# A change to a kernel

A Trainium2 kernel in raw Bass. Each change is traced through the code before it is run; then its result is given, and at the end why.

## The inputs

From the reference program:

~~~python
kernel_name = 'mk_hybrid_d1_jaxref_r8_fc9cd8'
~~~

The reference program's inputs, by name, type and shape:

~~~text
L0_attn_a_x: float32 [1, 1024, 256]
L0_attn_a_wq: float32 [2048, 256]
L0_attn_a_wk: float32 [512, 256]
L0_attn_a_wv: float32 [512, 256]
L0_attn_a_wo: float32 [256, 2048]
L0_attn_b_in_proj_w: float32 [1156, 256]
L0_attn_b_conv_w: float32 [640, 4]
L0_attn_b_conv_b: float32 [640]
L0_attn_b_dt_bias: float32 [4]
L0_attn_b_A_log: float32 [4]
L0_attn_b_D: float32 [4]
L0_attn_b_norm_w: float32 [512]
L0_attn_b_out_proj_w: float32 [256, 512]
L0_ffn_gate_w: float32 [8, 256]
L0_ffn_w_up: float32 [704, 256]
L0_ffn_w_gate: float32 [704, 256]
L0_ffn_w_down: float32 [256, 704]
L0_ffn_up_A: float32 [8, 16, 256]
L0_ffn_up_B: float32 [8, 704, 16]
L0_ffn_gate_A: float32 [8, 16, 256]
L0_ffn_gate_B: float32 [8, 704, 16]
L0_ffn_down_A: float32 [8, 16, 704]
L0_ffn_down_B: float32 [8, 256, 16]
~~~

## The kernel

This version passes the check below. Parts that the changes do not touch are left out, as marked.

~~~python
from contextlib import ExitStack
import numpy as np
import concourse.bass as bass
from concourse import mybir
F32 = mybir.dt.float32
F32R = mybir.dt.float32r
BF16 = mybir.dt.bfloat16
U16 = mybir.dt.uint16
U32 = mybir.dt.uint32
ALU = mybir.AluOpType
ACT = mybir.ActivationFunctionType
AX = mybir.AxisListType
P = 128
T = 1024
NT = T // P
D = 256
KB = D // P
HALF = T // 2
HT = NT // 2
# ... lines 20 to 43 left out
HB = -(-HID // P)
HIDP = HB * P
REST = HID % P
# ... lines 47 to 49 left out
INNER, NH, STATE, CONV = 512, 4, 64, 4
# ... lines 51 to 77 left out
def build(nc, ins, out, phases=4):
    ctx = ExitStack()
    with ctx:
# ... lines 81 to 122 left out
        PS = ctx.enter_context(nc.psum_tensor("psum", [P, 8, 512], F32))
        def bank(i):
            return PS[:, i, :]
# ... lines 126 to 139 left out
        s_cf, s_cb, s_par, s_out = sem("const_f32_in"), sem("const_bf16_in"), sem("params_in"), sem("out_stored")
# ... lines 141 to 144 left out
        def layer_norm(x_ready, xt_free, banks, banks_free):
            turn = ln_turns.pop(0)
            def xn(t):
                h, i = divmod(t, HT)
                return xn_in_xT[:, i // KB, i % KB, HALF * h:HALF * h + D]
            def need(e, name, n):
                e.wait_ge(LN[name], turn * LN_EVENTS[name] + n)
            def stats_dve(e, *tiles):
                for t in tiles:
                    x_ready(e, t)
# ... lines 155 to 158 left out
            def veps_dve(e, h):
                need(e, "aggr", HT * (h + 1))
                e.tensor_scalar(veps[:, HT * h:HT * h + HT], mv[:, HT * h:HT * h + HT, 1], LN_EPS, None,
                                ALU.add).then_inc(LN["veps"], 1)
            def rstd_pool(e, h):
                e.wait_ge(s_init, 1)
                need(e, "veps", h + 1)
                seg = slice(HT * h, HT * h + HT)
                e.tensor_tensor(rstd[:, seg], veps[:, seg], minus_half[:, seg], ALU.pow).then_inc(LN["rstd"], 1)
            def norm_dve(e, h):
                xt_free(e, h)
                need(e, "rstd", h + 1)
                for t in range(HT * h, HT * h + HT):
                    e.tensor_scalar(xn(t), x[:, t, :], mv[:, t, 0:1], rstd[:, t:t + 1],
                                    ALU.subtract, ALU.mult).then_inc(LN["xn"], 1)
            def tr_pe(e, h):
                banks_free(e, h)
                for i in range(HT):
                    need(e, "xn", HT * h + i + 1)
                    for k in range(KB):
                        m = e.transpose(bank(banks[h][k])[:, i * P:(i + 1) * P],
                                        xn(HT * h + i)[:, k * P:(k + 1) * P], ident)
                m.then_inc(LN["tr"], 1)
            def hi_act(e, h):
                need(e, "tr", h + 1)
                for k in range(KB):
                    e.activation(xT[:, HI, k, HALF * h:HALF * h + HALF], bank(banks[h][k]),
                                 ACT.Copy).then_inc(LN["hi"], 1)
            def lo_dve(e, h):
                for k in range(KB):
                    need(e, "hi", 2 * h + k + 1)
                    seg = slice(HALF * h, HALF * h + HALF)
                    e.tensor_tensor(xT[:, LO, k, seg], bank(banks[h][k]), f32(xT[:, HI, k, seg]),
# ... lines 192 to 199 left out
        def early(phase, stage, e, *args):
            if stage in phase["next"]:
                phase["next"][stage](e, *args)
        def attention():
# ... lines 204 to 223 left out
            s_q, s_qt, s_mask = sem("q_mm"), sem("q_ev"), sem("masked")
# ... lines 225 to 228 left out
            ln = layer_norm(lambda e, t: e.wait_ge(s_x[t // HT], 16), lambda e, h: None, ((0, 1), (2, 3)),
# ... lines 230 to 314 left out
            def pe(e):
# ... lines 316 to 424 left out
                for i in range(STEPS):
# ... lines 426 to 429 left out
                    if i == NU + 2:
                        early(phase, "tr0", e)
# ... lines 432 to 437 left out
                    if i == NU + 3:
                        early(phase, "logits0", e)
                    if i == NU + 4:
                        early(phase, "logits_tr0", e)
                early(phase, "lora_a0", e)
                early(phase, "base_x0", e)
            def act(e):
# ... lines 445 to 464 left out
                def exps(u, some=None):
# ... lines 466 to 468 left out
                    rows, parts, p = probs(u)
                    for n in range(parts) if some is None else some:
                        m = e.activation(p[:, n, :], p[:, n, :], ACT.Exp, bias=NEGM[0:rows, u % 4, n:n + 1],
                                         accum_out=DEN[0:rows, u % 4, n:n + 1])
# ... lines 473 to 502 left out
                for i in range(STEPS):
# ... lines 504 to 513 left out
                    if i == NU + 2:
                        early(phase, "hi0", e)
            def dve(e):
# ... lines 517 to 519 left out
                ln["stats"](e, *range(HT))
                ln["veps"](e, 0)
                ln["norm"](e, 0)
                ln["stats"](e, *range(HT, NT))
# ... lines 524 to 536 left out
                def recip(u):
                    rows, parts, p = probs(u)
# ... lines 539 to 541 left out
                    e.tensor_scalar(DENG[0:rows, u % 4, 0:parts], DEN[0:rows, u % 4, 0:parts], 1e-9, None,
                                    ALU.max).then_inc(s_dg, 1)
                    e.wait_ge(s_dg, u + 1)
                    e.reciprocal(RDEN[0:rows, u % 4, 0:parts], DENG[0:rows, u % 4, 0:parts]).then_inc(s_rd, 1)
                def row_max(u):
                    g, j = units[u]
                    rows, parts, masked = probs(u)
# ... lines 549 to 556 left out
                    e.tensor_tensor(masked, bank(u % 2)[0:rows, 0:n].rearrange("p (n k) -> p n k", n=parts),
                                    (cb[0:rows, B_M0:B_M1] if j == 0 else cb[0:rows, B_M1:B_END])
                                    .rearrange("p (n k) -> p n k", n=parts), ALU.add).then_inc(s_mask, 1)
# ... lines 560 to 562 left out
                    e.tensor_reduce(NEGM[0:rows, u % 4, 0:parts], masked, AX.X, ALU.max, negate=True).then_inc(s_max, 1)
# ... lines 564 to 584 left out
                def add(n):
                    e.wait_ge(s_y, n + 1)
                    if n >= NT:
                        e.wait_ge(s_add, n - NT + 1)
                    e.tensor_tensor(x[:, n % NT, :], bank(7)[:, 0:D], x[:, n % NT, :], ALU.add).then_inc(s_add, 1)
                for i in range(STEPS):
# ... lines 591 to 598 left out
                    if i == NU + 1:
                        early(phase, "norm0", e)
                    if i in y_tile:
                        add(y_tile[i])
                        if y_tile[i] >= (KV - 1) * NT:
                            early(phase, "stats", e, y_tile[i] % NT)
                    for step, stage in ((NU, "veps0"), (NU + 2, "lo0"), (NU + 3, "logits_copy0"), (NU + 4, "split0")):
                        if i == step:
                            early(phase, stage, e)
            def pool(e):
# ... lines 609 to 617 left out
                def normalise(u):
                    rows, parts, p = probs(u)
                    e.wait_ge(s_rd, u + 1)
                    r = RDEN[0:rows, u % 4, 0:parts]
# ... lines 622 to 626 left out
                    z = pz[0:rows, u % 3]
# ... lines 628 to 647 left out
                early(phase, "rstd0", e)
            def x_ready(e, t):
# ... lines 650 to 657 left out
            phase.update(sync=sync, pe=pe, act=act, dve=dve, pool=pool, x_ready=x_ready, queries_done=queries_done,
# ... lines 659 to 671 left out
        F_EVENTS = dict(lg=2, lgt=2, lgr=2, lgc=2, m8=NT, ix=NT, ixf=2, hot=4, top_dve=7, top_pe=4, ex=SLOTS,
                        wb=4, wbc=4, u=4, uhi=4, ulo=4, mk=4, mk0=2, mk1=2, mk2=2, um=16,
                        da=4, dd0=4, dd=4, dh=4, dl=4, y=4, add=4)
# ... lines 675 to 677 left out
        FS = {n: sem(f"ffn_{n}") for n in F_EVENTS}
        TOP_DVE = {n: i + 1 for i, n in enumerate(("mt", "gm", "dg", "nmc", "rs", "wt", "wlo"))}
        TOP_PE = {n: i + 1 for i, n in enumerate(("mtT", "nm", "sum", "wT"))}
        def ffn(tag, first, before):
# ... lines 682 to 700 left out
            wr_rhs = at(f"{tag}_weight_rows_rhs", [P, 2, HT, P], F32R, A_W + 20480)
# ... lines 702 to 707 left out
            turn = 0 if first else 1
            N = 2 * HB
            def need(e, name, n):
                e.wait_ge(FS[name], turn * F_EVENTS[name] + n)
            ln = layer_norm(before["x_ready"], before["xt_free"], ((before["spare"], 0), (6, 7)),
# ... lines 713 to 738 left out
            def sync(e):
                if not first:
# ... lines 741 to 757 left out
            def logits_tr(e, h):
                need(e, "lgt", h + 1)
                for i in range(HT):
# ... lines 761 to 763 left out
            def top(e, h):
                seg = slice(32 * h, 32 * h + 32)
                need(e, "lgr", h + 1)
                e.tensor_reduce(lg[:, seg].rearrange("p (t n) -> p t n", t=HT),
                                bank((1, 6)[h])[:, 0:HT * GW_K].rearrange("p (t w n) -> p t n w", t=HT, w=2),
                                AX.X, ALU.add).then_inc(FS["lgc"], 1)
                need(e, "lgc", h + 1)
                for t in range(HT * h, HT * h + HT):
                    e.max(m8[:, t, :], lg[:, 8 * t:8 * t + 8]).then_inc(FS["m8"], 1)
                need(e, "m8", HT * (h + 1))
                if h:
                    e.tensor_reduce(MT, m8[:, :, 0:2].rearrange("p t k -> p k t"), AX.X, ALU.max).then_inc(FS["top_dve"], 1)
            def top_index(e, h):
                seg = slice(32 * h, 32 * h + 32)
                for t in range(HT * h, HT * h + HT):
                    e.max_index(idx[:, 8 * t:8 * t + 8], m8[:, t, :], lg[:, 8 * t:8 * t + 8]).then_inc(FS["ix"], 1)
                need(e, "ix", HT * (h + 1))
                e.tensor_copy(lg[:, seg], idx[:, seg]).then_inc(FS["ixf"], 1)
            def lora_a(e, h, parts=(0, 1)):
                if h == 0:
                    weights(e, [0])
                    before["banks_free2"](e)
                else:
                    need(e, "mk0", 1)
                    need(e, "mk1", 1)
                for which in parts:
                    for k in range(KB):
                        m = three(e, bank(4 + which), lambda w: upA(which, w, k),
                                  lambda w: xT[:, w, k, half(h)], k == 0, k == KB - 1)
                    m.then_inc(FS["u"], 1)
            MASK_BANK = ((4, 5), (3, 3))
            LORA_COLS = (slice(0, HALF // 2), slice(HALF // 2, HALF))
            MASK_STEP = HB - 2
            ORDER = list(range(HB)) + [0, 1, 2, HB - 1] + list(range(3, HB - 1))
            PACKED = [i for i in range(N) if ORDER[i] == HB - 1]
            assert len(ORDER) == N and PACKED[0] == MASK_STEP + 1
            def masks(e, h, s):
                need(e, "hot", 2 * h + s + 1)
                if h == 0:
                    need(e, "ulo", 2)
                elif s == 0:
                    need(e, "t1", MASK_STEP)
                else:
                    need(e, "mk0", 2)
                for t in range(HT):
                    m = e.matmul(bank(MASK_BANK[h][s])[:, t * P:(t + 1) * P], hot[:, s, HT * h + t, :], identb,
                                 start=True, stop=True)
                m.then_inc(FS["mk"], 1)
            def to_bank(i, which):
                return bank(i % 2 if i in PACKED else 2 * which + i % 2)
            def base_x(e, i, parts=(0, 1)):
                h, b = i // HB, ORDER[i]
                weights(e, [1 + b])
                if i == 0:
                    before["banks_free2"](e)
                if i == 1:
# ... lines 820 to 834 left out
            def pe(e):
# ... lines 836 to 871 left out
                e.transpose(bank(7)[:, 2 * P:3 * P], w_rep, ident).then_inc(FS["top_pe"], 1)
                base_lora(e, 1)
                second(0)
                weigh(0)
                def down(i):
                    h, b = i // HB, ORDER[i]
                    opens, closes = i % HB == 0, i % HB == HB - 1
                    if i == 0:
                        need(e, "wbc", 4)
                        need(e, "ulo", 4)
                    if h == 1 and opens:
                        need(e, "dd0", 2)
                    for s in range(SLOTS):
                        need(e, "chl", 2 * i + s + 1)
                        if i in PACKED:
                            if s == 0:
                                e.wait_ge(s_fwx, 1)
                            need(e, "cx", 2 * h + s + 1)
                            for w in (HI, LO):
                                m = e.matmul(bank(6 + s), blk(HI, b, FB_DA, ER), ch_hl[:, i % 2, s, w, :],
                                             start=False, stop=closes and w == LO)
                        else:
                            m = three(e, bank(6 + s), lambda w: blk(w, b, FB_DA, ER),
# ... lines 895 to 906 stand in the diff
                                             mix_hl[:, i % 2, w, t * P:(t + 1) * P], blk(HI, b, FB_DN, D),
                                             start=False, stop=False, skip_group_check=True)
                            continue
                        m = three(e, bank(4 + t // 2)[:, (t % 2) * D:(t % 2 + 1) * D],
                                  lambda w: mix_hl[:, i % 2, w, t * P:(t + 1) * P],
                                  lambda w: blk(w, b, FB_DN, D),
                                  opens and t % 2 == 0, False, skip_group_check=True)
                    m.then_inc(FS["d"], 1)
                def lora_down(h):
                    weights(e, [NPIECE - 1])
                    for t in range(HT):
                        if t % 2 == 0:
                            need(e, "dl", 2 * h + t // 2 + 1)
                        m = three(e, bank(4 + t // 2)[:, (t % 2) * D:(t % 2 + 1) * D],
                                  lambda w: d_hl[:, w, t * P:(t + 1) * P], lambda w: w_hl[:, w, F_DB:F_DB + D],
                                  False, True, skip_group_check=True)
                        if t % 2:
                            m.then_inc(FS["y"], 1)
                for i in range(N + 2):
                    if 2 <= i < N:
                        base_x(e, i)
                        if i == 2:
                            weigh(1)
                        if i == MASK_STEP + 1:
                            masks(e, 1, 0)
                        base_lora(e, i)
                    if i == N:
                        early(phase, "tr0", e)
                    if 2 <= i <= N:
                        second(i - 1)
                    if i == MASK_STEP + 1:
                        masks(e, 1, 1)
                    if i == HB + 2:
                        lora_down(0)
                    if i == N + 1:
                        early(phase, "in_proj0", e)
                    if i >= 2:
                        down(i - 2)
                early(phase, "in_proj_z0", e)
                lora_down(1)
            def act(e):
                def split(*pieces):
                    if first:
# ... lines 950 to 959 left out
                if first:
# ... lines 961 to 978 left out
                def silu(i, s):
                    need(e, "ab"[s], i + 1)
                    if i >= 1:
                        need(e, f"t{s}", i)
                    packed = i in PACKED
                    rows, at_rows = (slice(0, REST), slice(REST, P)) if packed else (slice(0, P), slice(0, P))
                    e.activation(sil[at_rows, s, :], bank(i % 2)[rows, :], ACT.Silu).then_inc(FS[f"sil{s}"], 1)
# ... lines 986 to 989 left out
                silu(0, 0)
                need(e, "top_dve", TOP_DVE["wlo"])
                for t in range(HT):
# ... lines 993 to 998 left out
                silu(0, 1)
# ... lines 1000 to 1004 left out
                    e.activation(ch_hl[:, i % 2, s, HI, :], ch[:, i % 2, s, :], ACT.Copy).then_inc(FS["chh"], 1)
                def hi_parts(i):
                    if first and i == 0:
                        weights(e, [3])
                    if i < N - 1:
                        hi_slot(i, 0)
                    hi_slot(i, 1)
                    if i == 0:
                        weights_out(1)
                    need(e, "mix", i + 1)
                    e.activation(mix_hl[:, i % 2, HI, :], mix[:, i % 2, :], ACT.Copy).then_inc(FS["mxh"], 1)
                def lora_hi(h):
                    for n, cols in enumerate(LORA_COLS):
                        need(e, "dd", 2 * h + n + 1)
                        if h:
                            need(e, "y", n + 1)
                        e.activation(d_hl[:, HI, cols], dd[:, 2, cols], ACT.Copy).then_inc(FS["dh"], 1)
                for i in range(N + 1):
                    if i == HB + 2:
                        lora_hi(0)
                    if i == MASK_STEP + 1:
                        mask_out(1, 0)
                    if 1 <= i < N:
# ... lines 1028 to 1037 stand in the diff
                        hi_parts(i - 1)
                    if i == 1:
                        split(5)
                    if i == 2:
                        split(6, 7)
                    if i == MASK_STEP and first:
                        e.wait_ge(s_fwl, HB + 1)
                        stacked = slice(F_BLK + (HB - 1) * FB + FB_DN, F_BLK + HB * FB)
                        e.activation(w_hl[0:REST, HI, stacked], f32(w_hl[0:REST, LO, stacked]),
                                     ACT.Copy).then_inc(s_fwx, 1)
                    if i == N - 5:
                        early(phase, "w_hi0", e)
                    if i == N - 3:
                        early(phase, "w_hi_out", e)
                    if i == N - 1:
                        early(phase, "hi0", e)
                early(phase, "w_hi_in", e)
                lora_hi(1)
            def dve(e):
                def split(*pieces):
                    if first:
                        for n in pieces:
                            w_lo(e, n)
                def one_hot(h):
                    need(e, "ixf", h + 1)
                    seg = slice(HT * h, HT * h + HT)
                    for s in range(SLOTS):
                        e.tensor_tensor(hot[:, s, seg, :], repeat(cb[:, B_ECOL:B_ECOL + P], HT),
# ... lines 1066 to 1077 left out
                def gated(i, s):
# ... lines 1079 to 1082 left out
                    rows = slice(REST, P) if packed else slice(0, P)
                    e.tensor_tensor(tt[rows, s, :], to_bank(i, 1)[rows, :], sil[rows, s, :],
                                    ALU.mult).then_inc(FS[f"t{s}"], 1)
                def masked(h, *parts):
                    for n in parts:
                        s, which, w = n // 4, n // 2 % 2, n % 2
                        if n == 0:
                            need(e, "ulo", 2 * h + 2)
                            need(e, "mk0", h + 1)
                        if n == 4:
                            need(e, "mk2", h + 1)
                        e.tensor_tensor(um_hl[:, h, s, which, w, :], f32(us_hl[:, h, which, w, :]),
                                        mT[:, (0, 2)[s], half(h)], ALU.mult).then_inc(FS["um"], 1)
# ... lines 1096 to 1107 left out
                masked(0, 0)
# ... lines 1109 to 1112 left out
                masked(0, 1)
                need(e, "top_pe", TOP_PE["nm"])
                e.tensor_copy(NM, bank(7)[:, P:P + 2]).then_inc(FS["top_dve"], 1)
                masked(0, 2, 3)
# ... lines 1117 to 1126 left out
                masked(0, 4, 5)
                need(e, "wrh", 1)
                e.scalar_tensor_tensor(out=wr, in0=f32(wr), scalar=par[:, CS_LO:CS_LO + 1], in1=bank(7)[:, 2 * P:3 * P],
                                       op0=ALU.mult, op1=ALU.add).then_inc(FS["top_dve"], 1)
                gated(0, 0)
                masked(0, 6, 7)
# ... lines 1133 to 1148 left out
                def mixed(i):
# ... lines 1150 to 1155 left out
                    e.tensor_tensor(mix[:, i % 2, :], ch[:, i % 2, 0, :], ch[:, i % 2, 1, :], ALU.add).then_inc(FS["mix"], 1)
                def lo_slot(i, s):
                    need(e, "chh", 2 * i + s + 1)
                    rows = slice(REST, P) if i in PACKED else slice(0, P)
                    e.tensor_tensor(ch_hl[rows, i % 2, s, LO, :], ch[rows, i % 2, s, :],
                                    f32(ch_hl[rows, i % 2, s, HI, :]), ALU.subtract).then_inc(FS["chl"], 1)
                def lo_parts(i):
                    if i < N - 1:
                        lo_slot(i, 0)
                    lo_slot(i, 1)
                    need(e, "mxh", i + 1)
                    rows = slice(REST, P) if i in PACKED else slice(0, P)
                    e.tensor_tensor(mix_hl[rows, i % 2, LO, :], mix[rows, i % 2, :],
                                    f32(mix_hl[rows, i % 2, HI, :]), ALU.subtract).then_inc(FS["mxl"], 1)
                def lora_mask(h):
                    if h:
                        need(e, "dl", 2 * h)
                    for s in range(SLOTS):
                        need(e, "da", 2 * h + s + 1)
                        e.scalar_tensor_tensor(out=dd[:, s, :], in0=bank(6 + s), scalar=ALPHA, in1=mT[:, s, half(h)],
                                               op0=ALU.mult, op1=ALU.mult).then_inc(FS["dd0"], 1)
                    need(e, "dd0", 2 * (h + 1))
                    for cols in LORA_COLS:
                        e.tensor_tensor(dd[:, 2, cols], dd[:, 0, cols], dd[:, 1, cols], ALU.add).then_inc(FS["dd"], 1)
                    for n, cols in enumerate(LORA_COLS):
                        need(e, "dh", 2 * h + n + 1)
                        if h:
# ... lines 1183 to 1190 stand in the diff
                                        x[:, t:t + 2, :], ALU.add).then_inc(FS["add"], 1)
                for i in range(N + 1):
                    if i == HB + 2:
                        lora_mask(0)
                    if i == 0:
                        a_lo(1)
# ... lines 1197 to 1203 stand in the diff
                        masked(1, 2, 3)
                    if i == HB + 3:
                        early(phase, "stats", e, *range(HT))
                        early(phase, "veps0", e)
# ... lines 1208 to 1243 stand in the diff
                for t in range(HT):
                    m = e.tensor_scalar(wr_rhs[:, 1, t, :], f32(wr), par[:, WR_HALF + HT + t:WR_HALF + HT + t + 1], None,
                                        ALU.mult)
                m.then_inc(FS["wr1"], 1)
                def zeros(h, s):
                    need(e, f"ch{s}", PACKED[h])
                    e.memset(tt[0:REST, s, :], 0.0).then_inc(FS["z"], 1)
                def stacked_rows(h):
                    i = PACKED[h]
                    need(e, "z", 2 * h + 2)
                    need(e, "d", i - 1)
                    for s in range(SLOTS):
                        need(e, f"ch{s}", i + 1)
                        e.tensor_copy(ch_hl[0:REST, i % 2, s, LO, :], ch[REST:P, i % 2, s, :]).then_inc(FS["cx"], 1)
                        need(e, "cx", 2 * h + s + 1)
                    need(e, "mix", i + 1)
                    e.tensor_copy(mix_hl[0:REST, i % 2, LO, :], mix[REST:P, i % 2, :]).then_inc(FS["mx"], 1)
                    need(e, "mx", h + 1)
                zeros(0, 0)
                zeros(0, 1)
                stacked_rows(0)
                zeros(1, 0)
                early(phase, "rstd0", e)
                zeros(1, 1)
                stacked_rows(1)
            def split0(e):
                if first:
                    for n in (0, 1):
                        w_lo(e, n)
            phase.update(early_stages(ln))
            phase.update(sync=sync, pe=pe, act=act, dve=dve, pool=pool, split0=split0,
                         logits0=lambda e: logits(e, 0), logits_copy0=lambda e: logits_copy(e, 0),
                         logits_tr0=lambda e: logits_tr(e, 0),
                         lora_a0=lambda e: lora_a(e, 0), base_x0=lambda e: base_x(e, 0, (0,)),
                         x_ready=lambda e, t: need(e, "add", t // 2 + 1),
                         xt_free=lambda e, h: need(e, "a", HB * (h + 1)),
                         free=lambda e: need(e, "add", 4),
                         banks_free=lambda e: need(e, "t1", N - 1),
                         um0_done=lambda e: need(e, "b", HB), um1_done=lambda e: need(e, "b", N),
                         tt_done=lambda e: need(e, "ch1", N), base_done=lambda e: need(e, "t1", N))
            return phase
        def mixer(before):
            GAP = A_V + 2 * F_END * 4
            m_raw = at("ssd_w_raw", [P, M_END], F32, A_Q)
            W0 = 2 * KB * P
            assert M_CUTS[1] == W0 and M_CUTS[2] - M_CUTS[1] == M_CUTS[3] - M_CUTS[2] == 2 * W0
            w0 = [at(f"ssd_w0_{n}", [P, W0], F32R, o)[:, :] for n, o in (("hi", A_Q + 14336), ("lo", A_Q + 73728))]
            wz_hl = at("ssd_w_z_hl", [P, 2, 2 * W0], F32R, A_Q + 16384)
            wc_hl = at("ssd_w_conv_hl", [P, 2, 2 * W0], F32R, A_Q + 24576)
            w_out = [at(f"ssd_w_out_{n}", [P, NH * D], F32R, o)[:, :] for n, o in (("hi", GAP), ("lo", A_Q + 75776))]
            assert 4 * M_END <= 14336
            sd = at("ssd_small", [P, 13 * 32], F32, GAP + 4096)
            assert GAP + 4096 + 13 * 128 <= A_W
            zs = at("silu_z", [P, NH, T], F32, A_W + 8192)
            dt_in = at("dt_in", [P, T], F32, A_W + 24576)
            cb_pre = at("conv_cb", [P, T], F32, A_W + 28672)
            xs = at("xs", [P, NH, T], F32, A_Q + 32768)
            xsD = at("xs_D", [P, NH, T], F32, A_Q + 49152)
            bcT = at("bcT", [P, 2, T], F32, A_Q + 65536)
            halo = small[:, 0:CB * (CONV - 1)].rearrange("p (b k) -> p b k", b=CB)
            parts = small[:, 64:64 + CB * (CONV - 1)].rearrange("p (b k) -> p b k", b=CB)
            carry = small[:, 32:32 + CB * (CONV - 1)].rearrange("p (b k) -> p b k", b=CB)
# ... lines 1306 to 1336 left out
            ln = layer_norm(before["x_ready"], before["xt_free"], ((0, 2), (1, 3)),
# ... lines 1338 to 1345 left out
            is_conv = lambda b: b != 1 and b < CB
            convs = [n for n, (b, h) in enumerate(order) if is_conv(b)]
            others = [n for n, (b, h) in enumerate(order) if not is_conv(b)]
            NC = len(convs)
            CONV_RUNS = ((0,), (1,), (2, 3), (4,), (5,), (6, 7), (8, 9))
            def cv_at(i, tap):
                done = 0
                for run in CONV_RUNS:
                    if i in run:
                        return done + (tap - 1) * len(run) + run.index(i) + 1
                    done += TAPS * len(run)
            def cv_count(i):
                return cv_at(i - 1, TAPS)
            def bank_taken(e, n):
                if n in convs:
                    e.wait_ge(S["cv"], cv_count(convs.index(n) + 1))
                else:
                    e.wait_ge(S["ipz"], others.index(n) + 1)
            def piece(n):
                return slice(M_CUTS[n], M_CUTS[n + 1])
            def w_part(b, which, k):
                if b < 2:
                    return w0[which][:, (b * KB + k) * P:(b * KB + k + 1) * P]
# ... lines 1369 to 1375 stand in the diff
            def w_lo0(e):
                e.wait_ge(S["wh"], W_ORDER.index("0") + 1)
                e.tensor_tensor(w0[LO], m_raw[:, piece(0)], f32(w0[HI]), ALU.subtract).then_inc(S["wl"], 1)
                e.wait_ge(S["wl"], WL_ORDER.index("0") + 1)
                second = lambda w: w0[w][:, KB * P:2 * KB * P].rearrange("p (k n) -> p k n", k=KB)[:, :, NH:DT_ROWS]
                e.tensor_copy(second(HI), f32(second(LO))).then_inc(S["wl"], 1)
            def w_hi_out(e):
                for h in range(NH):
                    o = M_OUT + h * D
                    m = e.activation(w_out[HI][:, h * D:(h + 1) * D], m_raw[:, o:o + D], ACT.Copy,
                                     scale=par[:, PR_NW + h:PR_NW + h + 1])
                m.then_inc(S["wh"], 1)
            def w_lo_out(e):
                e.wait_ge(S["wh"], W_ORDER.index("out") + 1)
                for h in range(NH):
                    o = M_OUT + h * D
                    m = e.scalar_tensor_tensor(out=w_out[LO][:, h * D:(h + 1) * D], in0=m_raw[:, o:o + D],
                                               scalar=par[:, PR_NW + h:PR_NW + h + 1],
                                               in1=f32(w_out[HI][:, h * D:(h + 1) * D]), op0=ALU.mult, op1=ALU.subtract)
                m.then_inc(S["wl"], 1)
            def w_hi_in(e):
                before["um1_done"](e)
                e.activation(wz_hl[:, HI, :], m_raw[:, piece(2)], ACT.Copy).then_inc(S["wh"], 1)
# ... lines 1399 to 1407 left out
            def in_proj(e, n):
                b, h = order[n]
                e.wait_ge(S["wl"], WL_ORDER.index("0" if b < 2 else "c" if b < CB else "z") + 1)
# ... lines 1411 to 1413 left out
                if b == 1:
                    e.wait_ge(S["wl"], WL_ORDER.index("dt") + 1)
# ... lines 1416 to 1440 left out
            def pe(e):
# ... lines 1442 to 1466 left out
                def decays(c):
# ... lines 1468 to 1475 left out
                    rows = rhs_cs.rearrange("p h l -> p (h l)")
                    e.matmul(bank(0), sel[:, c % 2, :], rows, start=True, stop=False)
# ... lines 1478 to 1521 left out
                def project(c):
                    if c == 0:
                        e.wait_ge(S["wl"], WL_ORDER.index("out") + 1)
# ... lines 1525 to 1539 left out
                for i in range(NT + 3):
# ... lines 1541 to 1544 left out
                    if i == NT + 1:
                        early(phase, "tr0", e)
# ... lines 1547 to 1551 left out
                for stage in ("logits0", "lora_a0", "logits_tr0", "base_x0"):
                    early(phase, stage, e)
            def act(e):
# ... lines 1555 to 1572 left out
                def silu(i):
                    b, h = order[convs[i]]
                    e.wait_ge(S["cv"], cv_count(i + 1))
                    if h:
                        e.wait_ge(S["join"], CONVS.index(b) + 1)
                    if b == 0:
                        e.wait_ge(S["bcz"], 1)
                        for n, rows in enumerate((slice(STATE, P), slice(0, STATE))):
                            m = e.activation(bcT[0:STATE, n, half(h)], cb_pre[rows, half(h)], ACT.Silu)
                        m.then_inc(S["sl"], 1)
                        return
                    e.activation(dst(b)[:, half(h)], dst(b)[:, half(h)], ACT.Silu).then_inc(S["sl"], 1)
# ... lines 1585 to 1591 left out
                silu(0)
                last_tap(8)
                last_tap(9)
                silu(1)
# ... lines 1596 to 1605 left out
                silu(2)
                silu_z(16)
                silu(3)
                silu_z(17)
                silu(4)
# ... lines 1611 to 1613 left out
                for i in range(NC // 2, NC):
                    silu(i)
                e.wait_ge(S["cm"], 3)
                e.activation(DA, DA, ACT.Exp).then_inc(S["da"], 1)
                for i in range(NT + 2):
# ... lines 1619 to 1648 left out
                    if i in (0, HT - 1):
                        h = i // (HT - 1)
# ... lines 1651 to 1661 left out
                early(phase, "hi0", e)
            def dve(e):
                ln["stats"](e, *range(HT, NT))
                ln["veps"](e, 1)
                def conv(*run):
                    for n, d in enumerate(range(1, CONV)):
                        for i in run:
# ... lines 1669 to 1675 left out
                            e.scalar_tensor_tensor(out=out[:, d:HALF], in0=src[:, 0:HALF - d], scalar=tap,
                                                   in1=out[:, d:HALF], op0=ALU.mult, op1=ALU.add).then_inc(S["cv"], 1)
# ... lines 1678 to 1683 left out
                e.tensor_reduce(t3(V), bank(7)[:, 0:NT * DT_ROWS].rearrange("p (t w h) -> p t h w", t=NT, w=2),
                                AX.X, ALU.add).then_inc(S["dt_dve"], 1)
                e.wait_ge(S["dt_dve"], 1)
                e.tensor_tensor(t3(V), t3(V), repeat(par[:, PR_DTB:PR_DTB + NH], NT), ALU.add).then_inc(S["dt_dve"], 1)
# ... lines 1688 to 1697 left out
                e.scalar_tensor_tensor(out=cm, in0=f32(cm), scalar=par[:, CS_LO:CS_LO + 1], in1=bank(0)[:, 0:P],
                                       op0=ALU.mult, op1=ALU.add).then_inc(S["cm"], 1)
# ... lines 1700 to 1702 left out
                for i in range(NT + 4):
                    if i >= 4:
                        c = i - 4
                        e.wait_ge(S["O"], c + 1)
                        e.tensor_scalar(VE[:, c:c + 1], bank(6 + c % 2)[:, D:D + 1], 1.0 / INNER, 1e-5, ALU.mult,
                                        ALU.add).then_inc(S["ve"], 1)
# ... lines 1709 to 1718 left out
                    if 2 <= i < NT + 2:
# ... lines 1720 to 1722 left out
                        if c < SUMMED:
# ... lines 1724 to 1726 left out
                            e.tensor_reduce(g2s[:, c % 2, :], g2[c % 2].rearrange("p h l -> p l h"), AX.X,
                                            ALU.add).then_inc(S["gs"], 1)
                    if 1 <= i <= NT:
                        c = i - 1
                        new = st[(c + 1) % 2]
                        if c < NT - 1:
                            e.wait_ge(S["St"], c + 1)
                            add = bank(5).rearrange("p (h l) -> p h l", h=NH)
                            if c:
                                e.wait_ge(S["st1"], c)
                                e.wait_ge(S["Y"], c)
                                e.tensor_tensor(new, add, st_t, ALU.add).then_inc(S["st"], 1)
                            else:
                                e.tensor_copy(new, add).then_inc(S["st"], 1)
# ... lines 1741 to 1744 left out
                        e.wait_ge(S["xd"], (NH - 1) * (1 if c < HT else 2))
                        e.wait_ge(S["xda"], 1 if c < HT else 2)
                        e.tensor_tensor(gy[c % 2], bank(4).rearrange("p (h l) -> p h l", h=NH), xsD[:, :, tile(c)],
                                        ALU.add).then_inc(S["y"], 1)
                    if i == NT + 3:
                        early(phase, "logits_copy0", e)
                    if i >= 4:
                        c = i - 4
                        e.wait_ge(S["ri"], c + 1)
                        e.scalar_tensor_tensor(out=x[:, c, :], in0=bank(6 + c % 2)[:, 0:D], scalar=RI[:, c:c + 1],
                                               in1=x[:, c, :], op0=ALU.mult, op1=ALU.add).then_inc(S["fin"], 1)
                        early(phase, "stats", e, c)
                        if c == HT - 1:
                            early(phase, "veps0", e)
                    if i == NT:
                        early(phase, "norm0", e)
                    if i == NT + 1:
                        early(phase, "lo0", e)
            t3 = lambda a: a.rearrange("p (t h) -> p t h", h=NH)
            def pool(e):
# ... lines 1765 to 1767 left out
                for i, b in enumerate(CONVS):
# ... lines 1769 to 1774 left out
                    e.tensor_tensor(carry[:, b, 0:2], carry[:, b, 0:2], parts[:, b, 0:2], ALU.add).then_inc(S["part"], 1)
                    e.wait_ge(S["part"], 2 * i + 2)
                    e.tensor_tensor(carry[:, b, 0:1], carry[:, b, 0:1], parts[:, b, 2:3], ALU.add).then_inc(S["carry"], 1)
# ... lines 1778 to 1788 left out
                def join(i):
# ... lines 1790 to 1793 left out
                    e.tensor_tensor(out, out, carry[:, b, :], ALU.add).then_inc(S["join"], 1)
# ... lines 1795 to 1797 left out
                step(e.tensor_scalar(U1, E1, 1.0, None, ALU.add))
                step(e.tensor_scalar(D1, U1, -1.0, None, ALU.add))
                step(e.tensor_scalar(Z1, D1, 0.0, None, ALU.is_equal))
                step(e.tensor_tensor(N1, D1, Z1, ALU.add))
# ... lines 1802 to 1805 left out
                step(e.tensor_tensor(N1, L1, Z1, ALU.add))
                step(e.tensor_tensor(SP, N1, SP, ALU.mult))
                step(e.tensor_tensor(DT, SP, RL, ALU.add))
                e.wait_ge(S["wl"], len(WL_ORDER))
# ... lines 1810 to 1815 left out
                e.tensor_scalar(mask_r, repeat(upto, NH), -1.0, -MASKED, ALU.add, ALU.mult).then_inc(S["mb"], 1)
                join(0)
                e.wait_ge(S["cm"], 2)
                for h in range(NH):
                    m = e.tensor_scalar(rhs_cs[:, h, :], f32(cm), par[:, CS_RA + h:CS_RA + h + 1],
                                        par[:, CS_RB + h:CS_RB + h + 1], ALU.mult, ALU.add)
                m.then_inc(S["rhs"], 1)
                def select(c):
                    if c >= 2:
                        e.wait_ge(S["de"], c - 1)
                    e.tensor_scalar(sel[:, c % 2, :], f32(cm), par[:, CS_LA + c:CS_LA + c + 1],
                                    par[:, CS_LB + c:CS_LB + c + 1], ALU.mult, ALU.add).then_inc(S["sel"], 1)
# ... lines 1828 to 1834 left out
                for i in range(NT + 4):
                    if i == NT:
                        early(phase, "rstd0", e)
# ... lines 1838 to 1864 left out
            phase.update(w_hi0=w_hi0, w_lo0=w_lo0, w_hi_out=w_hi_out, w_lo_out=w_lo_out, w_hi_in=w_hi_in,
                         w_lo_z=w_lo_z, w_lo_conv=w_lo_conv, in_proj0=in_proj0, in_proj_z0=in_proj_z0)
            phase.update(sync=sync, pe=pe, act=act, dve=dve, pool=pool, spare=5, banks_free=banks_free,
                         banks_free2=banks_free2, us_free=lambda e: e.wait_ge(S["y"], NT),
                         x_ready=lambda e, t: e.wait_ge(S["fin"], t + 1),
                         xt_free=lambda e, h: e.wait_ge(S["ip"], 2 * NB),
                         free=lambda e: e.wait_ge(S["fin"], NT))
            return phase
        att = attention()
        chain = [att]
        if phases >= 2:
            chain.append(ffn("f0", True, chain[-1]))
        if phases >= 3:
            chain.append(mixer(chain[-1]))
        if phases >= 4:
            chain.append(ffn("f1", False, chain[-1]))
        for front, behind in zip(chain, chain[1:]):
            front["next"].update(behind)
        block = ctx.enter_context(nc.Block())
        @block.sync
        def _(e):
            for h in range(2):
                rows = ins["x"][HALF * h:HALF * h + HALF, :].rearrange("(t p) d -> p t d", p=P)
                e.dma_start(x[:, HT * h:HT * h + HT, :], rows).then_inc(s_x[h], 16)
                if h == 0:
                    e.dma_start(cf, ins["cf"]).then_inc(s_cf, 16)
            for ph in chain:
                ph["sync"](e)
            last = chain[-1]
            for t in range(0, NT, 2):
                last["x_ready"](e, t + 1)
                rows = out[P * t:P * (t + 2), :].rearrange("(t p) d -> p t d", p=P)
                e.dma_start(rows, x[:, t:t + 2, :]).then_inc(s_out, 16)
            e.wait_ge(s_out, 16 * NT // 2)
        @block.tensor
        def _(e):
            for n, ph in enumerate(chain):
                if n == 1:
                    e.wait_ge(s_par, 16)
                ph["pe"](e)
        @block.scalar
        def _(e):
            for n, ph in enumerate(chain):
                if n == 2:
                    e.wait_ge(s_par, 16)
                ph["act"](e)
        @block.vector
        def _(e):
            for n, ph in enumerate(chain):
                if n == 1:
                    e.wait_ge(s_par, 16)
                    e.wait_ge(s_cf, 16)
                ph["dve"](e)
        @block.gpsimd
        def _(e):
            for ph in chain:
                ph["pool"](e)
def constants():
    r, c = np.arange(P)[:, None], np.arange(P)[None, :]
    cf = np.concatenate([r == c, r > c, r <= c, np.ones((P, P))], 1)
# ... lines 1925 to 1987 left out
def kernel(**inputs):
# ... lines 1989 to 1992 left out
    ins = {k[3:]: nc.dram_tensor(k, v.shape, mybir.dt.from_np(v.dtype), kind="ExternalInput").ap()
# ... lines 1994 to 1998 left out
~~~

## The check

Each version is built for the chip and then run in the instruction-level simulator with its race detector on. The run must end, and the outputs must be finite and agree with the reference within bounds. A version can fail by a data race, a semaphore race, a deadlock, NaN or inf, wrong values, a read of memory that it has not written, or a refusal by the build. The simulator fills memory that was never written with NaN and refuses most reads of bytes that still belong to an earlier tile. The race detector takes semaphore waits and drains, with what follows from them, as order. Queue order serves between TensorE's matmuls and transposes, except in the row-tile case below; on another engine it does not order a compute instruction's write after an earlier compute instruction's read, whatever the distance. It also counts as data races, when nothing orders them, two engines on one PSUM bank and 32-partition quadrant, reads included; two matmuls from different row tiles of one tiling mode into one bank and quadrant; and two Pool instructions in which different Q7 cores both read or both write the same 16 partitions, the cores being counted from each operand's start partition. A wait on an engine's compute instruction covers its earlier compute instructions. Most reads of SBUF or PSUM bytes last written under another tensor's name are refused, padding included.

## Change 1, to the kernel above

~~~diff
--- before.py
+++ after.py
@@ -895,12 +895,12 @@
                                       lambda w: ch_hl[:, i % 2, s, w, :], opens, closes)
                         if closes:
                             m.then_inc(FS["da"], 1)
-                    if h == 1 and opens:
-                        need(e, "add", 2)
                     need(e, "mxl", i + 1)
                     if i in PACKED:
                         need(e, "mx", h + 1)
                     for t in range(HT):
+                        if h == 1 and opens and t % 2 == 0:
+                            need(e, "add", t // 2 + 1)
                         if i in PACKED:
                             for w in (HI, LO):
                                 m = e.matmul(bank(4 + t // 2)[:, (t % 2) * D:(t % 2 + 1) * D],
@@ -1028,10 +1028,10 @@
                         silu(i, 0)
                     if i == 1:
                         split(4)
+                    if i >= 2:
+                        silu(i - 1, 1)
                     if i == N:
                         hi_slot(i - 1, 0)
-                    if i >= 2:
-                        silu(i - 1, 1)
                     if i == MASK_STEP + 1:
                         mask_out(1, 1)
                     if i >= 1:
@@ -1183,8 +1183,8 @@
                             need(e, "y", n + 1)
                         e.tensor_tensor(d_hl[:, LO, cols], dd[:, 2, cols], f32(d_hl[:, HI, cols]),
                                         ALU.subtract).then_inc(FS["dl"], 1)
-                def add(h):
-                    for b in range(2):
+                def add(h, *banks):
+                    for b in banks:
                         need(e, "y", 2 * h + b + 1)
                         t = HT * h + 2 * b
                         e.tensor_tensor(x[:, t:t + 2, :], bank(4 + b).rearrange("p (t n) -> p t n", t=2),
@@ -1197,7 +1197,7 @@
                     if i == MASK_STEP + 1:
                         masked(1, 0, 1)
                     if i == MASK_STEP + 2:
-                        masked(1, 4, 5, 6, 7)
+                        masked(1, 4, 5)
                     if i < N and i != 1:
                         slot(i, 0)
                     if i == MASK_STEP + 1:
@@ -1208,36 +1208,38 @@
                     if i == HB + 4:
                         early(phase, "norm0", e)
                     if i == HB + 2:
+                        add(0, 0)
                         gated(i - 1, 1)
-                        add(0)
-                    if i == N:
-                        lo_slot(i - 1, 0)
+                        add(0, 1)
                     if i >= 1:
                         if i == 1:
                             gated(1, 0)
                         slot(i - 1, 1)
+                        if i == N:
+                            lo_slot(i - 1, 0)
                         mixed(i - 1)
                         if i == 1:
                             slot(1, 0)
                         lo_parts(i - 1)
                     if i == MASK_STEP + 1:
                         mask_diff(1)
+                    if i == MASK_STEP + 2:
+                        masked(1, 6, 7)
                     if 1 <= i <= 4:
                         split(i + 3)
                     if i == MASK_STEP - 2:
                         top_index(e, 1)
                     if i == MASK_STEP - 1:
                         one_hot(1)
-                    if i == N - 5:
-                        early(phase, "w_lo0", e)
                     if i == N - 2:
                         early(phase, "w_lo_out", e)
                     if i == N - 1:
                         early(phase, "lo0", e)
+                        early(phase, "w_lo0", e)
                 early(phase, "w_lo_z", e)
                 lora_mask(1)
                 early(phase, "w_lo_conv", e)
-                add(1)
+                add(1, 0, 1)
             def pool(e):
                 ln["rstd"](e, 1)
                 need(e, "top_dve", TOP_DVE["wlo"])
@@ -1369,7 +1371,7 @@
                 w, o = (wc_hl, 2) if b < CB else (wz_hl, CB)
                 return w[:, which, ((b - o) * KB + k) * P:((b - o) * KB + k + 1) * P]
             W_ORDER = ("0", "out", "z", "c")
-            WL_ORDER = ("0", "dt", "out", "z", "c")
+            WL_ORDER = ("out", "0", "dt", "z", "c")
             def w_hi0(e):
                 e.wait_ge(S["raw"], 16 * 4)
                 e.activation(w0[HI], m_raw[:, piece(0)], ACT.Copy).then_inc(S["wh"], 1)
~~~

### Trace

1. The diff, hunk by hunk.
- PE `down`: the single `need(e, "add", 2)` at `h == 1 and opens` becomes `need(e, "add", t // 2 + 1)` at t = 0 and t = 2. Banks 4 and 5, semaphore `add`.
- ACT, i == N: `silu(N-1, 1)` now precedes `hi_slot(N-1, 0)`. Semaphores `sil1`, `chh`.
- DVE `add(h)` becomes `add(h, *banks)`.
- DVE, i == MASK_STEP+2 = HB: `masked(1, 4, 5)` stays before `slot(i, 0)`.
- DVE, i == HB+2: `add(0, 0)`, `gated(HB+1, 1)`, `add(0, 1)`. At i == N, `lo_slot(N-1, 0)` moves behind `slot(N-1, 1)`. `masked(1, 6, 7)` lands after `lo_parts` and `mask_diff`. `w_lo0` moves from N-5 to the end of N-1. The tail calls `add(1, 0, 1)`.
- Mixer: `WL_ORDER` becomes ("out", "0", "dt", "z", "c").

2. `add` counts. `add(0, 0)` waits y >= 1, reads bank 4 and raises `add` to 1; `add(0, 1)` waits y >= 2, reads bank 5 and raises it to 2. The tail raises it to 3 and 4, matching `add=4` in `F_EVENTS`. In `lora_down(0)`, t = 1 closes bank 4 with y = 1 and t = 3 closes bank 5 with y = 2.
 In `down(HB)`, t = 0 and t = 1 write bank 4 after add >= 1, and t = 2 and t = 3 write bank 5 after add >= 2. Can PE write a bank that DVE is reading? While DVE reads bank 4, PE may be writing bank 5 in `lora_down`; while DVE reads bank 5, PE may be writing bank 4 in `down(HB)`. The Trainium skill's PSUM page puts the collision at one bank and quadrant, and these are different banks. In the second turn `need` adds 4, so the counts hold.

3. Is the start flag disturbed? The flag `opens and t % 2 == 0` clears bank 4 at t = 0 and bank 5 at t = 2. Each clear now follows the add that evacuated exactly that bank. PACKED is {HB-1, HB+3}, from `ORDER`, so i = HB takes the ordinary branch, and the new wait sits above both branches anyway.

4. Can `add(0, 0)` ahead of `gated(HB+1, 1)` form a cycle? PE at i = HB+2 issues `base_x(HB+2)`, `base_lora(HB+2)`, `second(HB+1)`, `lora_down(0)`, `down(HB)`. DVE reaches the add after `lora_mask(0)` and `slot(HB+2, 0)`.
 `lora_down(0)` needs `dl`, from `lora_mask(0)`; that needs `dh` from `lora_hi(0)`, the first ACT action of i = HB+2. PE issues `base_lora(HB+2)` and `second(HB+1)` before the second-slot gating of HB+1: `gated(HB+1, 1)` itself needs the result of `second(HB+1)`, so neither of those two can depend on it without deadlocking already. Their exact waits are left out. y = 1 therefore arrives.
 Then `gated(HB+1, 1)` needs `sil1`, which ACT gives by `silu(HB+1, 1)` after `silu(HB+2, 0)`; the latter needs `a` from PE work already issued and t0 from `slot(HB+1, 0)` one DVE trip earlier. PE blocked on add >= 2 in `down(HB)` holds nothing that this chain needs.

5. The i == N reorder. ACT does `silu(N-1, 0)` at trip N-1. At trip N it does `silu(N-1, 1)`, which waits for b = N from `second(N-1)` and t1 = N-1 from trip N-1 of DVE. Then come `hi_slot(N-1, 0)` and `hi_slot(N-1, 1)`, giving `chh` 2N-1 and 2N in that order.
 DVE does `slot(N-1, 1)`, then `lo_slot(N-1, 0)` with `need chh 2(N-1)+1 = 2N-1`, then `mixed`, then `lo_slot(N-1, 1)` with 2N. `silu` no longer waits behind the ch0 conversion, and DVE's gating comes first, so both queues moved the same way. `lo_parts` skips slot 0 at N-1, so `chl` runs 2N-1, 2N with none doubled. PE's `down(N-1)` waits for 2i+s+1, the same values. `ch` is read by `lo_slot` and `mixed` and is not overwritten after N-1 within the turn.

6. `masked` parts 6 and 7. Are the increments still in part order? Trip HB-1 does 0,1 and then 2,3; trip HB does 4,5 early and 6,7 late. `um` thus climbs 9..16 in the same order. Part 4's `need mk2` is unchanged, and 6,7 follow 4,5 on the same engine.
 Who consumes 6,7? They are slot 1, which = 1. In the first half DVE runs `gated(0, 0)` before `masked(0, 6, 7)`, so slot 0's base matmuls do not need parts 6,7 there; their consumer is `second`. In the second half `second(HB)` is issued by PE at trip HB+1.
 DVE before the moved call in trip HB needs `base_lora(HB)` (slot 0), `second(HB-1)` (first half), and ACT's `chh` and `mxh` for HB-1, none of which wait on `second(HB)`. No cycle follows if `base_lora(HB)` waits as its first-half twin must. Its wait lines are left out, and nothing printed shows otherwise.

7. Is the data for 6,7 still present? `us_hl[:, 1, ...]` and `mT[:, 2, half(1)]` are read one stretch later in the same trip. `um1_done` is `b >= N`, behind all consumption of h = 1, and `lora_mask` only reads `mT`. `w_hi_in`, which waits on `um1_done`, is therefore far behind.

8. `w_lo0` and `WL_ORDER`. DVE order is now `w_lo_out` at N-2 (wl = 1), `w_lo0` at N-1 (wl = 2, then its own wait index("0")+1 = 2, then the copy to 3), `w_lo_z` 4, `w_lo_conv` 5. The list gives out 1, 0 2, dt 3, z 4, c 5: exact.
 `w_lo_out` still waits for wh >= 2 under `W_ORDER`, met by ACT's `w_hi_out` at N-3; `w_hi0` at N-5 gave 1. `in_proj` and `project` use the same list; Pool's wait is for its length, 5.

9. Does the delay overrun a buffer? `w0[LO]` is A_Q+73728, 512 × 4 = 2048 bytes, ending at 75776 where `w_out` LO starts. `w0[HI]` is A_Q+14336..16384, below `wz_hl`. `m_raw` ends by 14336. None is overwritten by the later `w_hi_in`, whose outputs run from 16384 to 32768.

10. Deadlock around `w_lo0`: at N-1 it follows `lo0`, which needs ACT `hi0` (trip N-1), which needs PE `tr0` (i == N). `tr0` is ahead of `in_proj0` (i == N+1), the first PE wait on wl = 2. The t1 = N-1 side is met by `slot(N-2, 1)` earlier in DVE's own trip. The chain runs forward only. f1 has no next phase, so `early` does nothing there.

11. Forecast: no fault is seen. The riskiest new access is PE's write of bank 4 while DVE still has bank 5 to add, closed by `need(e, "add", t // 2 + 1)` and the per-bank increment. The residual risk is a left-out `um` wait of `base_lora(HB)`. The version is expected to pass.

Verdict before the run: it passes the check (chance of passing: 87 in 100).

### Result

The version passed the check. It also gave the right result on a Trainium2 chip.

## Why change 1 passed

A near version failed with a data race:

~~~text
PsumBankConflict: PSUM bank conflict (core 0): DVE READ(psum) and the earlier PE WRITE(psum) both use PSUM bank 4, partitions 0-31, and nothing orders them: the earlier instruction is PE instruction #2714 and engine DVE is only synchronized with PE instructions through #2711.
Prior Instruction I-3905 :  PE Matmult out=[dt.float32@psum_set+2304:[[4096, 128], [1, 256]]] in=[dt.float32r@ffn_w_hl_63_set+7424:[[15360, 128], [1, 256]], dt.float32r@f1_d_hl_154_set+640:[[1024, 128], [1, 128]]] start_tensor_calc=False stop_tensor_calc=True tile_size=(128, 128) tile_position=(0, 0)  update:S[ffn_y]++1
[cut]
~~~

From that version to this one (the hunks that bear on the fault; 2 others are left out):

~~~diff
--- before.py
+++ after.py
@@ -792,8 +792,4 @@
                                   lambda w: xT[:, w, k, half(h)], k == 0, k == KB - 1)
                     m.then_inc(FS["u"], 1)
-            def by_tile(h):
-                return h == 1 and not first
-            def added(t):
-                return t - HT + 3 if by_tile(t // HT) else t // 2 + 1
             MASK_BANK = ((4, 5), (3, 3))
             LORA_COLS = (slice(0, HALF // 2), slice(HALF // 2, HALF))
@@ -925,5 +921,5 @@
                                   lambda w: d_hl[:, w, t * P:(t + 1) * P], lambda w: w_hl[:, w, F_DB:F_DB + D],
                                   False, True, skip_group_check=True)
-                        if t % 2 or by_tile(h):
+                        if t % 2:
                             m.then_inc(FS["y"], 1)
                 for i in range(N + 2):
@@ -1190,10 +1186,8 @@
                 def add(h, *banks):
                     for b in banks:
-                        for n in range(2 if by_tile(h) else 1):
-                            t, nt = (HT * h + 2 * b + n, 1) if by_tile(h) else (HT * h + 2 * b, 2)
-                            need(e, "y", added(t + nt - 1))
-                            e.tensor_tensor(x[:, t:t + nt, :],
-                                            bank(4 + b).rearrange("p (t n) -> p t n", t=2)[:, n:n + nt, :],
-                                            x[:, t:t + nt, :], ALU.add).then_inc(FS["add"], 1)
+                        need(e, "y", 2 * h + b + 1)
+                        t = HT * h + 2 * b
+                        e.tensor_tensor(x[:, t:t + 2, :], bank(4 + b).rearrange("p (t n) -> p t n", t=2),
+                                        x[:, t:t + 2, :], ALU.add).then_inc(FS["add"], 1)
                 for i in range(N + 1):
                     if i == HB + 2:
~~~

The likeliest break was the evacuation of banks 4 and 5, where `add` on DVE and `lora_down` or `down` on PE share PSUM. Each bank holds two token tiles.

In this version `if t % 2:` raises `y` only after the second tile of a bank. `need(e, "y", 2 * h + b + 1)` then lets DVE read the bank whole, when PE has finished with it. In the other direction, `need(e, "add", t // 2 + 1)` holds `down(HB)` off each bank until its add is done.

The near version raised `y` per tile where `by_tile(h)` held: second half, not first turn. Its DVE add read one tile's columns. The message agrees: the PE write at +2304 is 4 × 512 + 256, the second tile of bank 4, with `f1_d_hl` as operand and `S[ffn_y]++1`. DVE was ordered only through #2711, and the gap to #2714 fits the three matmuls of one tile. The read is likely the `add` of the first tile, running while PE wrote the second.

The rule comes from the message, the check and the Trainium skill's PSUM page alike: two engines collide on one bank and quadrant. That disjoint columns collide too is stated by the page alone. The near version on a chip: not run here.

The trace in hindsight. The forecast was right. Step 2 decided it: it counted `y` and `add` per bank and allowed only different banks to overlap. It worked the case through for `lora_down(0)` and gave the tail only its `add` counts, though `lora_down(1)` with `add(1, 0, 1)` is where the near version failed; the same two lines protect it.



Steps 4, 6, 8 and 10 rested partly on left-out lines: the waits of `base_lora` and `second`, the increments of `w_lo_z` and `w_lo_conv`, and the mixer's `layer_norm` arguments. The pass settles the open doubt about the wait of `base_lora(HB)` for the simulator; the chip run shows a right result.

To carry over. When an evacuation of PSUM is split into smaller pieces, check that each completion count the reader waits for covers every write already issued to the bank, and that the writer waits for that read before it writes the bank again: disjoint columns of one bank and quadrant still conflict between two engines.
